# A change to a kernel

A Trainium2 kernel in Tile. Each change is traced through the code before it is run; then its result is given, and at the end why.

## The reference

~~~python
import numpy as np
import jax
import jax.numpy as jnp
def _softmax(x, axis=-1):
    return jax.nn.softmax(x, axis=axis)
def _gelu(x):
    return jax.nn.gelu(x, approximate=True)
def _silu(x):
    return jax.nn.silu(x)
def _sigmoid(x):
    return jax.nn.sigmoid(x)
def _layernorm(x, axis=-1, eps=1e-05):
    m = jnp.mean(x, axis=axis, keepdims=True)
    v = jnp.var(x, axis=axis, keepdims=True)
    return (x - m) / jnp.sqrt(v + eps)
def _scatter_add(tgt, idx, src, axis=0):
    return tgt.at[idx].add(src)
def _segment_sum(src, seg, n):
    return jax.ops.segment_sum(src, seg, n)
kernel_name = 'mk_gnn_preln_d2_gnn_r16_b816f7'
def setup_inputs(seed: int=0):
    np.random.seed(seed)
    _w = jnp.asarray
    def _rec_inputs():
        import jax
        import jax.numpy as jnp
        _gk = jax.random.key(seed)
        x = -0.000202 + 1 * jax.random.normal(jax.random.fold_in(_gk, 1), (6250, 128), jnp.float32)
        _s = jax.random.randint(jax.random.fold_in(_gk, 2), (100000,), 0, 6250, jnp.int32)
        _d = jax.random.randint(jax.random.fold_in(_gk, 3), (100000,), 0, 6250, jnp.int32)
        _loop = jnp.arange(6250, dtype=jnp.int32)
        src = jnp.concatenate([_s, _d, _loop])
        dst = jnp.concatenate([_d, _s, _loop])
        _o = jnp.argsort(dst, stable=True)
        src = src[_o]
        dst = dst[_o]
        return (x, src, dst)
    x, src, dst = _rec_inputs()
    def _L0_gnn_setup():
        import jax, jax.numpy as jnp
        import numpy as np
        N = 3125
        E = 50000
        D = 128
        L = 2
        EPS = 1e-05
        def _layer_norm(y, g, b):
            mu = jnp.mean(y, axis=-1, keepdims=True)
            var = jnp.mean((y - mu) ** 2, axis=-1, keepdims=True)
            return (y - mu) * jax.lax.rsqrt(var + EPS) * g + b
        key = jax.random.key(seed)
        ks = jax.random.split(key, 16)
        x = jax.random.normal(ks[0], (N, D), dtype=jnp.float32)
        edge_index = jax.random.randint(ks[1], (2, E), 0, N, dtype=jnp.int64)
        s = 1.0 / np.sqrt(D)
        s2 = 1.0 / np.sqrt(2 * D)
        return {'x': x, 'edge_index': edge_index, 'W_enc': jax.random.normal(ks[2], (D, D), jnp.float32) * s, 'b_enc': jnp.zeros((D,), jnp.float32), 'msg_W1': jax.random.normal(ks[3], (L, D, 2 * D), jnp.float32) * s2, 'msg_b1': jnp.zeros((L, D), jnp.float32), 'msg_W2': jax.random.normal(ks[4], (L, D, D), jnp.float32) * s, 'msg_b2': jnp.zeros((L, D), jnp.float32), 'upd_W': jax.random.normal(ks[5], (L, D, 2 * D), jnp.float32) * s2, 'upd_b': jnp.zeros((L, D), jnp.float32), 'ln_g': jnp.ones((L, D), jnp.float32), 'ln_b': jnp.zeros((L, D), jnp.float32), 'W_out': jax.random.normal(ks[6], (D, D), jnp.float32) * s, 'b_out': jnp.zeros((D,), jnp.float32)}
    _L0_gnn_all = _L0_gnn_setup()
    _L0_gnn_in = {k: v for k, v in _L0_gnn_all.items() if k in ('W_enc', 'b_enc', 'msg_W1', 'msg_b1', 'msg_W2', 'msg_b2', 'upd_W', 'upd_b', 'ln_g', 'ln_b', 'W_out', 'b_out')}
    del _L0_gnn_all
    def _L1_gnn_setup():
        import jax, jax.numpy as jnp
        import numpy as np
        NUM_LAYERS = 3
        HIDDEN = 128
        N_NODES = 3125
        N_EDGES = 37500
        key = jax.random.key(seed)
        ks = jax.random.split(key, 5)
        x = jax.random.normal(ks[0], (N_NODES, HIDDEN), dtype=jnp.float32)
        edge_index = jax.random.randint(ks[1], (2, N_EDGES), 0, N_NODES, dtype=jnp.int32)
        scale = 1.0 / np.sqrt(HIDDEN)
        Wl = jax.random.uniform(ks[2], (NUM_LAYERS, HIDDEN, HIDDEN), jnp.float32, -scale, scale)
        bl = jnp.zeros((NUM_LAYERS, HIDDEN), dtype=jnp.float32)
        Wr = jax.random.uniform(ks[3], (NUM_LAYERS, HIDDEN, HIDDEN), jnp.float32, -scale, scale)
        return {'x': x, 'edge_index': edge_index, 'Wl': Wl, 'bl': bl, 'Wr': Wr}
    _L1_gnn_all = _L1_gnn_setup()
    _L1_gnn_in = {k: v for k, v in _L1_gnn_all.items() if k in ('Wl', 'bl', 'Wr')}
    del _L1_gnn_all
    return {'x': x, 'src': src, 'dst': dst, 'L0_gnn_W_enc': _L0_gnn_in['W_enc'], 'L0_gnn_b_enc': _L0_gnn_in['b_enc'], 'L0_gnn_msg_W1': _L0_gnn_in['msg_W1'], 'L0_gnn_msg_b1': _L0_gnn_in['msg_b1'], 'L0_gnn_msg_W2': _L0_gnn_in['msg_W2'], 'L0_gnn_msg_b2': _L0_gnn_in['msg_b2'], 'L0_gnn_upd_W': _L0_gnn_in['upd_W'], 'L0_gnn_upd_b': _L0_gnn_in['upd_b'], 'L0_gnn_ln_g': _L0_gnn_in['ln_g'], 'L0_gnn_ln_b': _L0_gnn_in['ln_b'], 'L0_gnn_W_out': _L0_gnn_in['W_out'], 'L0_gnn_b_out': _L0_gnn_in['b_out'], 'L1_gnn_Wl': _L1_gnn_in['Wl'], 'L1_gnn_bl': _L1_gnn_in['bl'], 'L1_gnn_Wr': _L1_gnn_in['Wr']}
def reference(x, src, dst, L0_gnn_W_enc, L0_gnn_b_enc, L0_gnn_msg_W1, L0_gnn_msg_b1, L0_gnn_msg_W2, L0_gnn_msg_b2, L0_gnn_upd_W, L0_gnn_upd_b, L0_gnn_ln_g, L0_gnn_ln_b, L0_gnn_W_out, L0_gnn_b_out, L1_gnn_Wl, L1_gnn_bl, L1_gnn_Wr):
    import jax
    import jax.numpy as jnp
    def _L0_gnn_ref(x, edge_index, W_enc, b_enc, msg_W1, msg_b1, msg_W2, msg_b2, upd_W, upd_b, ln_g, ln_b, W_out, b_out):
        import jax, jax.numpy as jnp
        import numpy as np
        N = 3125
        E = 50000
        D = 128
        L = 2
        EPS = 1e-05
        def _layer_norm(y, g, b):
            mu = jnp.mean(y, axis=-1, keepdims=True)
            var = jnp.mean((y - mu) ** 2, axis=-1, keepdims=True)
            return (y - mu) * jax.lax.rsqrt(var + EPS) * g + b
        h = x @ W_enc.T + b_enc
        row, col = (edge_index[0], edge_index[1])
        n_layers = msg_W1.shape[0]
        for l in range(n_layers):
            m = jnp.concatenate([h[row], h[col]], axis=-1)
            m = jax.nn.relu(m @ msg_W1[l].T + msg_b1[l])
            m = m @ msg_W2[l].T + msg_b2[l]
            agg = jax.ops.segment_sum(m, col, num_segments=h.shape[0])
            upd = jnp.concatenate([h, agg], axis=-1) @ upd_W[l].T + upd_b[l]
            h = _layer_norm(h + upd, ln_g[l], ln_b[l])
        return h @ W_out.T + b_out
    def _L1_gnn_ref(x, edge_index, Wl, bl, Wr):
        import jax, jax.numpy as jnp
        import numpy as np
        NUM_LAYERS = 3
        HIDDEN = 128
        N_NODES = 3125
        N_EDGES = 37500
        src = edge_index[0]
        dst = edge_index[1]
        n = x.shape[0]
        deg = jax.ops.segment_sum(jnp.ones(src.shape[0], dtype=x.dtype), dst, num_segments=n)
        inv_deg = (1.0 / jnp.maximum(deg, 1.0))[:, None]
        h = x
        for i in range(NUM_LAYERS):
            agg = jax.ops.segment_sum(h[src], dst, num_segments=n) * inv_deg
            h = agg @ Wl[i].T + bl[i] + h @ Wr[i].T
            if i < NUM_LAYERS - 1:
                h = jax.nn.relu(h)
        return h
    edge_index = jnp.stack([src, dst])
    h = jnp.maximum(_layernorm(x, axis=-1), 0.0)
    x = x + _L0_gnn_ref(h, edge_index, L0_gnn_W_enc, L0_gnn_b_enc, L0_gnn_msg_W1, L0_gnn_msg_b1, L0_gnn_msg_W2, L0_gnn_msg_b2, L0_gnn_upd_W, L0_gnn_upd_b, L0_gnn_ln_g, L0_gnn_ln_b, L0_gnn_W_out, L0_gnn_b_out)
    h = jnp.maximum(_layernorm(x, axis=-1), 0.0)
    x = x + _L1_gnn_ref(h, edge_index, L1_gnn_Wl, L1_gnn_bl, L1_gnn_Wr)
    return x
_drawn_inputs = setup_inputs
def setup_inputs(seed=0):
    import zlib
    import numpy as np
    out = dict(_drawn_inputs(seed))
    spreads = {'L0_gnn_b_enc': (0.0, 0.1),
     'L0_gnn_msg_b1': (0.0, 0.1),
     'L0_gnn_msg_b2': (0.0, 0.1),
     'L0_gnn_upd_b': (0.0, 0.8),
     'L0_gnn_ln_g': (1.0, 0.2),
     'L0_gnn_ln_b': (0.0, 0.1),
     'L0_gnn_b_out': (0.0, 0.1),
     'L1_gnn_bl': (0.0, 0.1)}
    factors = {}
    for name, (base, spread) in spreads.items():
        noise = np.random.default_rng([zlib.crc32(name.encode()), seed]).standard_normal(out[name].shape)
        drawn = base * np.exp(spread * noise) if base else spread * noise
        out[name] = jnp.asarray(drawn.astype(out[name].dtype))
    for name, factor in factors.items():
        out[name] = (out[name] * factor).astype(out[name].dtype)
    return out
~~~

## The kernel

This version passes the check below.

~~~python
from contextlib import ExitStack
import concourse.bass as bass
import concourse.tile as tile
from concourse import mybir
from concourse._compat import with_exitstack
from concourse.bass import ds
from concourse.masks import make_identity
F32 = mybir.dt.float32
BF16 = mybir.dt.bfloat16
F32R = mybir.dt.float32r
U8 = mybir.dt.uint8
F16 = mybir.dt.float16
I32 = mybir.dt.int32
AF = mybir.ActivationFunctionType
OP = mybir.AluOpType
AX = mybir.AxisListType
PSUM = bass.MemoryType.PSUM
DRAM = bass.MemoryType.DRAM
D = 128
B = 128
C = 36
STEP = 16
G = 13
FAR = 8192
EPS = 1e-5
ENC, OUT = 0, 11
A1, B1, W2, UH, UA = ([1 + 5 * l + k for l in range(2)] for k in range(5))
WL, WR = ([12 + 2 * l + k for l in range(3)] for k in range(2))
W2R = [18, 19]
NW = 20
C_ENC, C_OUT = 0, 9
C_B2, C_UB, C_G, C_B = ([1 + 4 * l + k for l in range(2)] for k in range(4))
C_BL = [10, 11, 12]
NV = 13
R_B1, R_UB, R_OUT, R_BL = [0, 1], [2, 3], 4, [5, 6, 7]
NR = 8
@with_exitstack
def gnn_kernel(ctx: ExitStack, tc: tile.TileContext, x, src, dst, weights, columns, rows, out, edges):
    nc = tc.nc
    dram = ctx.enter_context(tc.tile_pool(name="dram", bufs=1, space=DRAM))
    const = ctx.enter_context(tc.tile_pool(name="const", bufs=1))
    ident = const.tile([D, D], F32, name="ident")
    make_identity(nc, ident)
    miss_i = const.tile([1, 1], I32, name="miss_i")
    fast(tc, dram, ident, miss_i, x, src, dst, weights, columns, rows, out, edges)
    tc.strict_bb_all_engine_barrier()
    missed = nc.values_load(miss_i[0:1, 0:1], min_val=0, max_val=1,
                            skip_runtime_bounds_check_because="a comparison's result")
    with tc.If(missed > 0):
        general(tc, dram, ident, x, src, dst, weights, columns, rows, out)
def fast(tc, dram, ident, miss_i, x, src, dst, weights, columns, rows, out, edges):
    nc = tc.nc
    N = x.shape[0]
    NB = N // B
    NK = NB + 1
    NOUT = out.shape[0]
    EP = dst.shape[1] * 128
    edg = dram.tile([EP, 4], F16, name="edg")
    cnt = dram.tile([NB, B, NB, B], U8, name="cnt")
    svd = dram.tile([NB, NK * 2, B], BF16, name="svd")
    ohd = dram.tile([NB, B, NK * B], BF16, name="ohd")
    x1d = dram.tile([N, D], F32, name="x1d")
    with ExitStack() as ctx:
        keep = ctx.enter_context(tc.tile_pool(name="keep", bufs=1))
        psum = ctx.enter_context(tc.tile_pool(name="psum", bufs=1, space=PSUM))
        def one_hots(to, v):
            n = v.shape[1] // 2
            nc.vector.tensor_tensor(to, v.rearrange("p (r e) -> p r e", e=2).unsqueeze(2).to_broadcast([B, n, B, 2]),
                                    iota_2.unsqueeze(1).to_broadcast([B, n, B, 2]), OP.is_equal)
        def bank(name="mm"):
            return psum.tile([B, 512], F32, name=name, bufs=3 if name == "pe" else 1)
        first = [ENC, A1[0], B1[0], A1[1], B1[1], OUT, WL[0], WR[0], WL[1], WR[1], WL[2], WR[2]]
        at = {k: i for i, k in enumerate(first)}
        wt = keep.tile([D, len(first), D], F32, name="wt")
        col = keep.tile([D, NV], F32, name="col")
        row = keep.tile([B, NR, D], F32, name="row")
        nc.sync.dma_start(col, columns)
        nc.sync.dma_start(row, rows.to_broadcast([B, NR, D]))
        for k, i in at.items():
            nc.sync.dma_start(wt[:, i, :], weights[:, k, :])
        ident_b = keep.tile([B, B], BF16, name="ident_b")
        nc.vector.tensor_copy(ident_b, ident)
        eps = keep.tile([B, 1], F32, name="eps")
        nc.vector.memset(eps, EPS)
        iota_f = keep.tile([B, B], F32, name="iota_f")
        nc.gpsimd.iota(iota_f, pattern=[[1, B]], base=1, channel_multiplier=0, allow_small_or_imprecise_dtypes=True)
        iota = keep.tile([B, B], F16, name="iota")
        nc.vector.tensor_copy(iota, iota_f)
        iota_2 = keep.tile([B, B, 2], F16, name="iota_2")
        nc.vector.tensor_copy(iota_2, iota_f.unsqueeze(2).to_broadcast([B, B, 2]))
        iota_ck = keep.tile([B, C, NB], F16, name="iota_ck")
        nc.vector.tensor_copy(iota_ck, iota_f[:, :NB].unsqueeze(1).to_broadcast([B, C, NB]))
        part = keep.tile([B, 1], F32, name="part")
        nc.gpsimd.iota(part, pattern=[[0, 1]], base=1, channel_multiplier=1, allow_small_or_imprecise_dtypes=True)
        before = keep.tile([B, B], F16, name="before")
        nc.vector.tensor_scalar(before, iota_f, part, None, op0=OP.is_gt)
        upto = keep.tile([B, B], F16, name="upto")
        nc.vector.tensor_scalar(upto, iota_f, part, -1.0, op0=OP.is_ge, op1=OP.mult)
        ones_f = keep.tile([B, B], F32, name="ones_f")
        nc.vector.memset(ones_f, 1.0)
        a3, h2 = [None, None], [None, None]
        right = ExitStack()
        a3[0] = right.enter_context(tc.tile_pool(name="a3_0", bufs=1, side="right")).tile([B, NB, 3, D], BF16, name="a3_0")
        hT = keep.tile([D, N], F32, name="hT")
        deg = keep.tile([B, NB], F32, name="deg")
        inv = keep.tile([B, NB], F32, name="inv")
        start_i = keep.tile([1, NB], I32, name="start_i")
        w2ua = keep.tile([D, 2, D], F32, name="w2ua")
        uh1 = keep.tile([D, 2, D], F32, name="uh1")
        b2ua = keep.tile([B, 2, D], F32, name="b2ua")
        with tc.tile_pool(name="pre", bufs=1) as pre:
            n = dst.shape[1]
            tab = pre.tile([128, n, 4], F16, name="tab")
            for k, e in ((1, dst), (0, src)):
                v = pre.tile([128, n], I32, name="v", bufs=2)
                nc.sync.dma_start(v, e)
                for j, (op, by) in enumerate(((OP.arith_shift_right, 7), (OP.bitwise_and, B - 1))):
                    q = pre.tile([128, n], I32, name="q", bufs=2)
                    nc.vector.tensor_scalar(q, v, by, None, op0=op)
                    nc.scalar.activation(tab[:, :, 2 * j + k], q, AF.Copy, bias=0.0 if (k, j) == (1, 0) else 1.0)
            nc.sync.dma_start(edg.rearrange("(p j) k -> p j k", p=128), tab)
            m = n // STEP
            smp = tab.rearrange("p (m s) k -> p m s k", s=STEP)[:, :, 0, 1]
            less = pre.tile([128, NB, m], F16, name="less")
            wno = pre.tile([128, NB], F16, name="wno")
            nc.vector.tensor_scalar_add(wno, iota_f[:, :NB], -1.0)
            nc.vector.tensor_tensor(less, smp.unsqueeze(1).to_broadcast([128, NB, m]),
                                    wno.unsqueeze(2).to_broadcast([128, NB, m]), OP.is_lt)
            tot = pre.tile([128, NB], F32, name="tot")
            nc.vector.tensor_reduce(tot, less, AX.X, OP.add)
            p = bank()
            nc.tensor.matmul(p[:, :NB], ones_f, tot, start=True, stop=True)
            st = pre.tile([1, NB], F32, name="st")
            nc.vector.tensor_scalar(st, p[0:1, :NB], float(STEP), -float(STEP), op0=OP.mult, op1=OP.add)
            nc.vector.tensor_scalar(st, st, 0.0, float(EP - C * 128), op0=OP.max, op1=OP.min)
            nc.vector.tensor_copy(start_i, st)
            uw = pre.tile([D, 3, 2, D], F32, name="uw")
            for l in range(2):
                for j, k in enumerate((W2R[l], UA[l], UH[l])):
                    nc.sync.dma_start(uw[:, j, l, :], weights[:, k, :])
                p = bank()
                nc.tensor.matmul(p[:, :D], uw[:, 0, l, :], uw[:, 1, l, :], start=True, stop=True)
                b2 = pre.tile([D, B], F32, name="b2")
                nc.vector.tensor_copy(b2, col[:, C_B2[l]:C_B2[l] + 1].to_broadcast([D, B]))
                nc.tensor.matmul(p[:, D:2 * D], b2, uw[:, 1, l, :], start=True, stop=True)
                nc.vector.tensor_copy(w2ua[:, l, :], p[:, :D])
                nc.vector.tensor_copy(b2ua[:, l, :], p[:, D:2 * D])
                nc.vector.tensor_add(uh1[:, l, :], uw[:, 2, l, :], ident)
        work = ctx.enter_context(tc.tile_pool(name="work", bufs=2))
        def split(to, p):
            r = work.tile([B, D], F32, name="rest")
            nc.scalar.copy(to[:, 0], p)
            nc.vector.tensor_tensor(r, p, to[:, 0], OP.subtract)
            nc.vector.tensor_copy(to[:, 1], r)
            nc.vector.tensor_tensor(to[:, 2], r, to[:, 1], OP.subtract)
        def normalized(y):
            s = work.tile([B, 6], F32, name="bn_s")
            nc.vector.bn_stats(s, y)
            a = work.tile([B, 2], F32, name="bn_a")
            nc.vector.bn_aggr(a, s)
            r = work.tile([B, 1], F32, name="bn_r")
            nc.scalar.activation(r, a[:, 1:2], AF.Sqrt, bias=eps)
            nc.vector.reciprocal(r, r)
            z = work.tile([B, D], F32, name="z")
            nc.vector.tensor_scalar(z, y, a[:, 0:1], r, op0=OP.subtract, op1=OP.mult)
            return z
        def nodes(w):
            return slice(w * B, (w + 1) * B)
        def source_rows(w, l, to):
            p = bank()
            nc.tensor.matmul(p[:, :D], hT[:, nodes(w)], wt[:, at[A1[l]], :], start=True, stop=True)
            split(to[:, w], p[:, :D])
        def target_rows(w, l):
            p = bank()
            nc.tensor.matmul(p[:, :D], hT[:, nodes(w)], wt[:, at[B1[l]], :], start=True, stop=True)
            b = work.tile([B, D], F32, name="b")
            nc.vector.tensor_add(b, p[:, :D], row[:, R_B1[l], :])
            t = work.tile([B, 3, D], BF16, name="b3")
            split(t, b)
            return t
        def mean_rows(w, l, u, to):
            nc.scalar.activation(to[:, w, 0, :], u, AF.Relu)
            nc.vector.scalar_tensor_tensor(to[:, w, 1, :], u, 0.0, to[:, w, 0, :].bitcast(F32),
                                           op0=OP.max, op1=OP.subtract)
            p = bank()
            nc.tensor.transpose(p[:, :B], u, ident)
            t = work.tile([D, B], F32, name="uT")
            nc.scalar.activation(t, p[:, :B], AF.Relu)
            yield
            q = bank()
            nc.tensor.matmul(q[:, :D], t, wt[:, at[WR[l]], :], start=True, stop=True)
            nc.vector.tensor_add(hT[:, nodes(w)], q[:, :D], row[:, R_BL[l], :])
            yield
        with tc.tile_pool(name="enc", bufs=2) as enc:
            for g in range(0, NB, 4):
                k = min(4, NB - g)
                xr = enc.tile([B, 4, D], F32, name="xr")
                nc.sync.dma_start(xr[:, :k, :], x[g * B:(g + k) * B, :].rearrange("(k p) f -> p k f", p=B))
                pz = bank("pe")
                for j in range(k):
                    nc.tensor.transpose(pz[:, j * B:(j + 1) * B], normalized(xr[:, j, :]), ident)
                zT = enc.tile([D, 4 * B], F32, name="zT")
                nc.scalar.activation(zT[:, :k * B], pz[:, :k * B], AF.Relu)
                ph = bank("pe")
                nc.tensor.matmul(ph[:, :k * B], wt[:, at[ENC], :], zT[:, :k * B], start=True, stop=True)
                nc.scalar.activation(hT[:, g * B:(g + k) * B], ph[:, :k * B], AF.Identity, bias=col[:, C_ENC:C_ENC + 1])
                for j in range(k):
                    source_rows(g + j, 0, a3[0])
        stage = ExitStack()
        both = stage.enter_context(tc.tile_pool(name="both", bufs=2))
        a3[1] = both.tile([B, NB, 3, D], BF16, name="a3_1", bufs=1)
        part_of = ExitStack()
        early = part_of.enter_context(tc.tile_pool(name="early", bufs=2))
        sv = {}
        def sort(w):
            first_edge = nc.values_load(start_i[0:1, w:w + 1], engines=[mybir.EngineType.SP], min_val=0,
                                        max_val=EP - C * 128, skip_runtime_bounds_check_because="clamped when computed")
            ed = early.tile([128, C, 4], F16, name="ed", bufs=3)
            nc.sync.dma_start(ed, edg[ds(first_edge, C * 128), :].rearrange("(p c) k -> p c k", c=C))
            yield
            key = early.tile([128, C], F16, name="key")
            nc.vector.scalar_tensor_tensor(key, ed[:, :, 1], float(w), ed[:, :, 0], op0=OP.is_equal, op1=OP.mult)
            H, Q = C // 2, C // 4
            oh = early.tile([128, C, NB], F16, name="oh", bufs=1)
            nc.vector.tensor_tensor(oh, key.unsqueeze(2).to_broadcast([128, C, NB]), iota_ck, OP.is_equal)
            yield
            half = early.tile([128, H, NB], F16, name="half", bufs=1)
            nc.vector.tensor_add(half, oh[:, :H], oh[:, H:])
            four = early.tile([128, 2, NB, Q + 1], F16, name="four", bufs=1)
            nc.vector.tensor_add(four[:, 0, :, 1:], half[:, :Q].rearrange("p c k -> p k c"), half[:, Q:].rearrange("p c k -> p k c"))
            tot = early.tile([128, NB], F16, name="tot")
            with nc.allow_low_precision("small integers"):
                nc.vector.tensor_reduce(tot, four[:, 0, :, 1:], AX.X, OP.add)
            yield
            pi = bank("so")
            nc.tensor.matmul(pi[:, :NB], before, tot, start=True, stop=False)
            nc.tensor.matmul(pi[:, 1:NB], upto, tot[:, :NB - 1], start=False, stop=True)
            nc.scalar.copy(four[:, 0, :, 0], pi[:, :NB])
            yield
            num, last = (four[:, x].rearrange("p k c -> p (k c)") for x in range(2))
            nc.vector.tensor_tensor_scan(last, num, num, 0.0, OP.add, OP.bypass)
            last = four[:, 1, :, 1:].rearrange("p k c -> p c k")
            upper = early.tile([128, H, NB], F16, name="upper", bufs=1)
            nc.scalar.copy(upper[:, Q:], last)
            nc.vector.tensor_sub(upper[:, :Q], last, half[:, Q:])
            yield
            run = early.tile([128, C, NB], F16, name="run", bufs=1)
            nc.vector.tensor_sub(run[:, :H], upper, oh[:, H:])
            nc.vector.tensor_mul(run[:, :H], run[:, :H], oh[:, :H])
            nc.vector.tensor_mul(run[:, H:], upper, oh[:, H:])
            yield
            rank = early.tile([128, C], F32, name="rank")
            nc.vector.tensor_reduce(rank, run, AX.X, OP.add)
            yield
            fit = early.tile([128, C], F16, name="fit")
            nc.vector.tensor_scalar(fit, rank, float(B), None, op0=OP.is_le)
            own = early.tile([128, C], F16, name="own")
            nc.vector.tensor_scalar(own, key, float(w + 1), None, op0=OP.is_equal)
            over = early.tile([128, C], F16, name="over")
            nc.vector.scalar_tensor_tensor(over, rank, float(B), own, op0=OP.is_gt, op1=OP.mult)
            place = early.tile([128, C], F16, name="place")
            nc.vector.scalar_tensor_tensor(place, over, 1.0 - B, rank, op0=OP.mult, op1=OP.add)
            yield
            pair = ed.bitcast(F32)[:, :, 1]
            v = early.tile([128, C, NK], F32, name="v", bufs=1)
            lo = early.tile([128, C], F32, name="lo")
            nc.vector.tensor_mul(lo, fit, pair)
            nc.vector.tensor_mul(v[:, :, NB], over, pair)
            nc.vector.tensor_tensor(v[:, :, :NB], oh, lo.unsqueeze(2).to_broadcast([128, C, NB]), OP.mult)
            halves = v.bitcast(F16)
            yield
            ps = bank("so")
            Q = 6
            picks = []
            for c in range(0, C, Q):
                picks.append(early.tile([128, Q // 2, B, 2], F16, name="pick", bufs=C // Q))
                one_hots(picks[-1], place[:, c:c + Q])
                if c % (2 * Q):
                    yield
            for c in range(C):
                nc.tensor.matmul(ps[:, :2 * NK], picks[c // Q][:, c % Q // 2, :, c % 2], halves[:, c, :],
                                 start=(c == 0), stop=(c == C - 1))
                if c % 12 == 11:
                    yield
            s = early.tile([B, 2, NK], F16, name="sv", bufs=3)
            nc.scalar.copy(s.rearrange("p k b -> p b k"), ps[:, :2 * NK].rearrange("p (b k) -> p b k", k=2))
            r = early.tile([B, 2 * NK], BF16, name="sv_b")
            nc.scalar.copy(r, ps[:, :2 * NK])
            yield
            pt = psum.tile([2 * NK, B], BF16, name="pt")
            nc.tensor.transpose(pt, r, ident_b)
            t = early.tile([2 * NK, B], BF16, name="sv_t")
            nc.scalar.copy(t, pt)
            nc.sync.dma_start(svd[w], t)
            sv[w] = s
            yield
        m_ring = [both.tile([B, 4, D + 1], F32, name=f"m{k}", bufs=1) for k in range(3)]
        for t in m_ring:
            nc.vector.memset(t[:, :, D:], 1.0)
        batches = [list(range(g, min(g + 4, NB))) for g in range(0, NB, 4)]
        batches[-1].append(NB)
        turn = [0]
        spread = {}
        def fetch(l, w, i):
            cols = batches[i]
            n, c0 = len(cols), cols[0]
            v = both.tile([B, 8, B], BF16, name="v_all", bufs=4)
            nc.sync.dma_start(v[:, :2 * n], svd[w:w + 1, 2 * c0:2 * (c0 + n), :].to_broadcast([B, 2 * n, B]))
            h = None
            if l == 1:
                h = late.tile([B, 4 * B], BF16, name="hd_b", bufs=4)
                nc.sync.dma_start(h[:, :n * B], ohd[w, :, c0 * B:(c0 + n) * B])
            spread[l, w, i] = v, h
        def node_hot(l, w, i):
            v, h = spread.pop((l, w, i))
            n = len(batches[i])
            t = both.tile([B, 4, 2, B], BF16, name="ot", bufs=4)
            nc.vector.tensor_scalar(t[:, :n].rearrange("p j k s -> p (j k) s"), v[:, :2 * n], part, None, op0=OP.is_equal)
            return t, h
        def hot_first(w, i):
            cols = batches[i]
            s, n, c0 = sv[w], len(cols), cols[0]
            hot = early.tile([B, 2, 2, B, 2], BF16, name="hot", bufs=3)
            for k in range(2):
                one_hots(hot[:, k, :n // 2], s[:, k, c0:c0 + n])
            t, _ = node_hot(0, w, i)
            hd = early.tile([B, 4, B], F32, name="hd", bufs=3)
            nc.scalar.copy(hd[:, :n].rearrange("p (r e) v -> p r e v", e=2), hot[:, 1, :n // 2].rearrange("p r v e -> p r e v"))
            nc.sync.dma_start(ohd[w, :, c0 * B:(c0 + n) * B], hot[:, 1, :n // 2].rearrange("p r v e -> p (r v e)"))
            return t, hd, hot
        def counts(w, i, hot, kept):
            cols = batches[i]
            n, c0 = len(cols), cols[0]
            pa = bank("pa")
            for j in range(n):
                nc.tensor.matmul(pa[:, j * B:(j + 1) * B], hot[:, 0, j // 2, :, j % 2], hot[:, 1, j // 2, :, j % 2], start=True, stop=True)
            ca = early.tile([B, 4, B], U8, name="ca", bufs=3)
            nc.scalar.copy(ca[:, :n], pa[:, :n * B].rearrange("p (j d) -> p j d", d=B))
            o = w - c0
            if 0 <= o < 4:
                kept.append(early.tile([B, B], F32, name="kept"))
                nc.scalar.copy(kept[0], pa[:, o * B:(o + 1) * B])
            blocks = min(n, NB - c0)
            for lo, hi in ((0, o), (o + 1, blocks)) if 0 <= o < 4 else ((0, blocks),):
                if lo < hi:
                    nc.sync.dma_start(cnt[w, :, c0 + lo:c0 + hi, :], ca[:, lo:hi])
            if cols[-1] == NB:
                c2 = early.tile([B, B], U8, name="c2")
                nc.vector.tensor_add(c2, kept[0], pa[:, (n - 1) * B:n * B])
                nc.sync.dma_start(cnt[w, :, w, :], c2)
        def hot_again(w, i):
            t, h = node_hot(1, w, i)
            n = len(batches[i])
            hd = late.tile([B, 4, B], F32R, name="hd_r", bufs=4)
            nc.scalar.copy(hd[:, :n].rearrange("p (r e) v -> p r e v", e=2),
                           h[:, :n * B].rearrange("p (r v e) -> p r e v", v=B, e=2))
            return t, hd, None
        def picked(w, l, cols, t, b3):
            n = len(cols)
            pe = bank("pe")
            for j, c in enumerate(cols):
                o = slice(j * D, (j + 1) * D)
                block = w if c == NB else c
                for k in range(3):
                    nc.tensor.matmul(pe[:, o], t[:, j, 0, :], a3[l][:, block, k, :], start=(k == 0), stop=False)
                for k in range(3):
                    nc.tensor.matmul(pe[:, o], t[:, j, 1, :], b3[:, k, :], start=False, stop=(k == 2))
            pe = pe[:, :n * D].rearrange("p (j f) -> p j f", f=D)
            if l == 0:
                m = m_ring[turn[0] % 3]
                turn[0] += 1
                nc.scalar.activation(m[:, :n, :D], pe, AF.Relu)
                return m
            m = late.tile([B, 4, 2, D], F32R, name="m_r", bufs=4)
            nc.scalar.activation(m[:, :n, 0, :], pe, AF.Relu)
            nc.vector.scalar_tensor_tensor(m[:, :n, 1, :], pe, 0.0, m[:, :n, 0, :].bitcast(F32),
                                           op0=OP.max, op1=OP.subtract)
            return m
        def summed(l, cols, m, hd, agg):
            F = 2 * D if l else D + 1
            for j, c in enumerate(cols):
                v = m[:, j].rearrange("p k f -> p (k f)") if l else m[:, j, :]
                nc.tensor.matmul(agg[:, :F], hd[:, j, :], v, start=(c == 0), stop=(c == NB))
        def update(w, l, agg):
            if l == 0:
                nc.vector.tensor_copy(deg[:, w:w + 1], agg[:, D:D + 1])
            else:
                xw = work.tile([B, D], F32, name="xw")
                nc.sync.dma_start(xw, x[nodes(w), :])
            s = work.tile([B, D], F32, name="agg_s")
            nc.scalar.copy(s, agg[:, :D])
            if l == 1:
                nc.vector.tensor_add(s, s, agg[:, D:2 * D])
            yield
            p = bank()
            nc.tensor.transpose(p[:, :B], s, ident)
            sT = work.tile([D, B], F32, name="agg_t")
            nc.scalar.copy(sT, p[:, :B])
            yield
            p = bank()
            nc.tensor.matmul(p[:, :D], sT, w2ua[:, l, :], start=True, stop=False)
            nc.tensor.matmul(p[:, :D], hT[:, nodes(w)], uh1[:, l, :], start=False, stop=True)
            y = work.tile([B, D], F32, name="y")
            nc.vector.scalar_tensor_tensor(y, b2ua[:, l, :], deg[:, w:w + 1], row[:, R_UB[l], :], op0=OP.mult, op1=OP.add)
            nc.vector.tensor_add(y, y, p[:, :D])
            z = normalized(y)
            yield
            p = bank()
            nc.tensor.transpose(p[:, :B], z, ident)
            nc.vector.tensor_scalar(hT[:, nodes(w)], p[:, :B], col[:, C_G[l]:C_G[l] + 1], col[:, C_B[l]:C_B[l] + 1],
                                    op0=OP.mult, op1=OP.add)
            yield
            if l == 0:
                source_rows(w, 1, a3[1])
                yield
                return
            p = bank()
            nc.tensor.matmul(p[:, :D], hT[:, nodes(w)], wt[:, at[OUT], :], start=True, stop=True)
            nc.vector.tensor_add(xw, xw, row[:, R_OUT, :])
            nc.vector.tensor_add(xw, xw, p[:, :D])
            nc.sync.dma_start(x1d[nodes(w), :], xw)
            z = normalized(xw)
            yield
            yield from mean_rows(w, 0, z, h2[0])
        behind = iter(())
        pending = []
        def settle(most):
            nonlocal behind
            while len(pending) > most:
                w, l, cols, m, hd, agg = pending.pop(0)
                if not agg:
                    agg.append(bank("agg"))
                summed(l, cols, m, hd, agg[0])
                if cols[-1] == NB:
                    for _ in behind:
                        pass
                    behind = update(w, l, agg[0])
                    next(behind)
        ahead = (None for w in range(NB) for _ in sort(w))
        while 0 not in sv:
            next(ahead)
        b3 = target_rows(0, 0)
        NI = len(batches)
        for l in range(2):
            if l == 1:
                part_of.close()
                right.close()
                h2[0] = ctx.enter_context(tc.tile_pool(name="h2_0", bufs=1, side="right")).tile(
                    [B, NB, 2, D], F32R, name="h2_0")
                late = part_of.enter_context(tc.tile_pool(name="late", bufs=2))
            def fetch_at(q):
                if q < NB * NI:
                    fetch(l, q // NI, q % NI)
            def hot_at(q):
                w, i = divmod(q, NI)
                if w == NB:
                    return None
                return hot_again(w, i) if l else hot_first(w, i)
            for q in range(3):
                fetch_at(q)
            hot = hot_at(0)
            for w in range(NB):
                agg, kept = [], []
                for i, cols in enumerate(batches):
                    q = w * NI + i
                    fetch_at(q + 3)
                    t, hd, h = hot
                    hot = hot_at(q + 1)
                    m = picked(w, l, cols, t, b3)
                    pending.append((w, l, cols, m, hd, agg))
                    settle(1 + l)
                    if l == 0:
                        counts(w, i, h, kept)
                    if i > l and (l or i % 2):
                        next(behind, None)
                    for _ in range(2 if i % 3 == 2 else 1):
                        next(ahead, None)
                    while i == NI - 4 and l == 0 and w + 1 < NB and w + 1 not in sv:
                        next(ahead)
                    if i == NI - 6 and (l, w) != (1, NB - 1):
                        b3_next = target_rows((w + 1) % NB, l + (w + 1) // NB)
                b3 = b3_next
        settle(0)
        nc.vector.tensor_scalar_max(inv, deg, 1.0)
        nc.vector.reciprocal(inv, inv)
        found = work.tile([B, 1], F32, name="found")
        nc.vector.tensor_reduce(found, deg, AX.X, OP.add)
        p = bank("so")
        nc.tensor.matmul(p[:, 0:1], ones_f, found, start=True, stop=True)
        nc.vector.tensor_scalar(found[0:1, :], p[0:1, 0:1], float(edges), None, op0=OP.not_equal)
        nc.vector.tensor_copy(miss_i, found[0:1, :])
        part_of.close()
        stage.close()
        h2[1] = ctx.enter_context(tc.tile_pool(name="h2_1", bufs=1, side="right")).tile([B, NB, 2, D], F32R, name="h2_1")
        mats = ctx.enter_context(tc.tile_pool(name="mats", bufs=3))
        R, K = 8, 4
        def averaged(l, g, n, p):
            s = work.tile([D, 4 * B], F32, name="sums")
            nc.scalar.copy(s[:, :n * B], p[:, :n * B])
            yield
            for j in range(n):
                w = g + j
                q = bank("pa")
                nc.tensor.matmul(q[:, :D], s[:, j * B:(j + 1) * B], wt[:, at[WL[l]], :], start=True, stop=True)
                u = work.tile([B, D], F32, name="u")
                nc.vector.scalar_tensor_tensor(u, q[:, :D], inv[:, w:w + 1], hT[:, nodes(w)], op0=OP.mult, op1=OP.add)
                if l < 2:
                    yield
                    yield from mean_rows(w, l + 1, u, h2[(l + 1) % 2])
                    continue
                xw = work.tile([B, D], F32, name="xw")
                nc.sync.dma_start(xw, x1d[nodes(w), :])
                nc.vector.tensor_add(u, u, xw)
                m = min(B, NOUT - w * B)
                nc.sync.dma_start(out[w * B:w * B + m, :], u[:m, :])
                yield
        turn = 0
        for l in range(3):
            for g in range(0, NB, 4):
                n = min(4, NB - g)
                p = bank("pe")
                for s in range(NB):
                    if s % R == 0:
                        r = min(R, NB - s)
                        c8 = mats.tile([B, 4, R, B], U8, name="c8")
                        nc.sync.dma_start(c8[:, :n, :r], cnt[g:g + n, :, s:s + r, :].rearrange("w p s d -> p w s d"))
                    if s % K == 0:
                        k = min(K, NB - s)
                        cf = mats.tile([B, K, 4, B], F32R, name="cf")
                        (nc.scalar.copy if turn % 2 else nc.vector.tensor_copy)(
                            cf[:, :k, :n].rearrange("p s w d -> p w s d"), c8[:, :n, s % R:s % R + k])
                        turn += 1
                    if s % 3 == 2:
                        next(behind, None)
                    for k in range(2):
                        nc.tensor.matmul(p[:, :n * B], h2[l % 2][:, s, k, :],
                                         cf[:, s % K, :n].rearrange("p w d -> p (w d)"),
                                         start=(s == 0 and k == 0), stop=(s == NB - 1 and k == 1))
                for _ in behind:
                    pass
                behind = averaged(l, g, n, p)
                next(behind, None)
        for _ in behind:
            pass
def general(tc, dram, ident, x, src, dst, weights, columns, rows, out):
    nc = tc.nc
    N = x.shape[0]
    NOUT = out.shape[0]
    NB = N // B
    NG = dst.shape[1] // G
    BC = 4
    FC = BC * B
    steps = [(b, min(BC, NB - b)) for b in range(0, NB, BC)]
    ctx = ExitStack()
    const = ctx.enter_context(tc.tile_pool(name="g_const", bufs=1))
    src_i = const.tile([B, NG * G], I32, name="src_i")
    dst_i = const.tile([B, NG * G], I32, name="dst_i")
    wt = const.tile([D, NW, D], F32, name="g_wt")
    col = const.tile([D, NV], F32, name="g_col")
    b1_row = const.tile([B, 2, D], F32, name="b1_row")
    nc.sync.dma_start(dst_i, dst)
    nc.sync.dma_start(src_i, src)
    nc.sync.dma_start(wt, weights)
    nc.sync.dma_start(col, columns)
    nc.sync.dma_start(b1_row, rows[:, R_B1[0]:R_B1[1] + 1, :].to_broadcast([B, 2, D]))
    mean_w = const.tile([D, D], F32, name="mean_w")
    nc.vector.memset(mean_w, 1.0 / D)
    ones = const.tile([B, D], F32, name="ones")
    nc.vector.memset(ones, 1.0)
    eps = const.tile([D, 1], F32, name="g_eps")
    nc.vector.memset(eps, EPS)
    iota = const.tile([B, FC], F32, name="g_iota")
    nc.gpsimd.iota(iota, pattern=[[1, FC]], base=0, channel_multiplier=0, allow_small_or_imprecise_dtypes=True)
    xT = const.tile([D, N], F32, name="g_xT")
    hT = const.tile([D, N], F32, name="g_hT")
    aggT = const.tile([D, N], F32, name="g_aggT")
    deg = const.tile([D, N], F32, name="g_deg")
    nc.vector.memset(deg, 0.0)
    tab_s = dram.tile([N, D], F32, name="tab_s")
    tab_d = dram.tile([N, D], F32, name="tab_d")
    def mm(psum, pairs, n):
        p = psum.tile([D, FC], F32, name="mm", bufs=4)
        for k, (w, r) in enumerate(pairs):
            nc.tensor.matmul(p[:, :n], w, r, start=(k == 0), stop=(k == len(pairs) - 1))
        return p[:, :n]
    def normalized(work, psum, y, n):
        d = work.tile([D, FC], F32, name="ln_d")
        s = work.tile([D, FC], F32, name="ln_s")
        nc.vector.tensor_sub(d[:, :n], y, mm(psum, [(mean_w, y)], n))
        nc.scalar.activation(s[:, :n], d[:, :n], AF.Square)
        v = mm(psum, [(mean_w, s[:, :n])], n)
        r = work.tile([D, FC], F32, name="ln_r")
        nc.scalar.activation(r[:, :n], v, AF.Sqrt, bias=eps)
        nc.vector.reciprocal(r[:, :n], r[:, :n])
        nc.vector.tensor_mul(d[:, :n], d[:, :n], r[:, :n])
        return d[:, :n]
    def table_rows(work, psum, b, nb, w0, nt, bias=None):
        p = psum.tile([B, BC, nt * D], F32, name="rows", bufs=2)
        r = work.tile([B, BC, nt * D], F32, name="rows_s")
        for k in range(nb):
            nc.tensor.matmul(p[:, k, :], hT[:, (b + k) * B:(b + k + 1) * B],
                             wt[:, w0:w0 + nt, :].rearrange("p t o -> p (t o)"), start=True, stop=True)
        nc.scalar.copy(r[:, :nb, :D], p[:, :nb, :D])
        nc.sync.dma_start(tab_s[b * B:(b + nb) * B, :].rearrange("(k p) f -> p k f", p=B), r[:, :nb, :D])
        if nt == 2:
            nc.vector.tensor_tensor(r[:, :nb, D:], p[:, :nb, D:],
                                    b1_row[:, bias:bias + 1, :].to_broadcast([B, nb, D]), OP.add)
            nc.sync.dma_start(tab_d[b * B:(b + nb) * B, :].rearrange("(k p) f -> p k f", p=B), r[:, :nb, D:])
    def dense(body):
        with tc.tile_pool(name="dense", bufs=2) as work, tc.tile_pool(name="dense_p", bufs=1, space=PSUM) as psum:
            for b, nb in steps:
                body(work, psum, b, nb, slice(b * B, (b + nb) * B), nb * B)
    def encode(work, psum, b, nb, c, n):
        xr = work.tile([B, BC, D], F32, name="g_xr")
        nc.sync.dma_start(xr[:, :nb, :], x[c, :].rearrange("(k p) f -> p k f", p=B))
        p = psum.tile([D, FC], F32, name="mm", bufs=4)
        for k in range(nb):
            nc.tensor.transpose(p[:, k * B:(k + 1) * B], xr[:, k, :], ident)
        nc.scalar.copy(xT[:, c], p[:, :n])
        z = normalized(work, psum, xT[:, c], n)
        nc.scalar.activation(z, z, AF.Relu)
        nc.vector.tensor_scalar(hT[:, c], mm(psum, [(wt[:, ENC, :], z)], n),
                                col[:, C_ENC:C_ENC + 1], None, op0=OP.add)
        table_rows(work, psum, b, nb, A1[0], 2, 0)
    def update(l):
        def body(work, psum, b, nb, c, n):
            t = work.tile([D, FC], F32, name="t")
            y = work.tile([D, FC], F32, name="g_y")
            nc.vector.scalar_tensor_tensor(t[:, :n], deg[:, c], col[:, C_B2[l]:C_B2[l] + 1],
                                           mm(psum, [(wt[:, W2[l], :], aggT[:, c])], n),
                                           op0=OP.mult, op1=OP.add)
            u = mm(psum, [(wt[:, UH[l], :], hT[:, c]), (wt[:, UA[l], :], t[:, :n])], n)
            nc.vector.scalar_tensor_tensor(y[:, :n], u, col[:, C_UB[l]:C_UB[l] + 1], hT[:, c],
                                           op0=OP.add, op1=OP.add)
            z = normalized(work, psum, y[:, :n], n)
            nc.vector.tensor_scalar(hT[:, c], z, col[:, C_G[l]:C_G[l] + 1], col[:, C_B[l]:C_B[l] + 1],
                                    op0=OP.mult, op1=OP.add)
            if l == 0:
                table_rows(work, psum, b, nb, A1[1], 2, 1)
                return
            nc.vector.scalar_tensor_tensor(xT[:, c], mm(psum, [(wt[:, OUT, :], hT[:, c])], n),
                                           col[:, C_OUT:C_OUT + 1], xT[:, c], op0=OP.add, op1=OP.add)
            z = normalized(work, psum, xT[:, c], n)
            nc.scalar.activation(hT[:, c], z, AF.Relu)
            table_rows(work, psum, b, nb, WL[0], 1)
            nc.vector.tensor_scalar_max(deg[:, c], deg[:, c], 1.0)
            nc.vector.reciprocal(deg[:, c], deg[:, c])
        return body
    def average(l):
        def body(work, psum, b, nb, c, n):
            u = work.tile([D, FC], F32, name="g_u")
            nc.vector.tensor_mul(u[:, :n], aggT[:, c], deg[:, c])
            p = mm(psum, [(wt[:, WR[l], :], hT[:, c])], n)
            nc.vector.scalar_tensor_tensor(u[:, :n], p, col[:, C_BL[l]:C_BL[l] + 1], u[:, :n],
                                           op0=OP.add, op1=OP.add)
            if l < 2:
                nc.scalar.activation(hT[:, c], u[:, :n], AF.Relu)
                table_rows(work, psum, b, nb, WL[l + 1], 1)
                return
            nc.vector.tensor_add(u[:, :n], u[:, :n], xT[:, c])
            p = psum.tile([B, BC, D], F32, name="rows", bufs=2)
            r = work.tile([B, BC, D], F32, name="rows_s")
            for k in range(nb):
                nc.tensor.transpose(p[:, k, :], u[:, k * B:(k + 1) * B], ident)
            nc.scalar.copy(r[:, :nb, :], p[:, :nb, :])
            for k in range(nb):
                m = min(B, NOUT - (b + k) * B)
                nc.sync.dma_start(out[(b + k) * B:(b + k) * B + m, :], r[:m, k, :])
        return body
    def gather(to, table, idx, j):
        nc.gpsimd.indirect_dma_start(out=to[:, j * D:(j + 1) * D], out_offset=None, in_=table[:, :],
                                     in_offset=bass.IndirectOffsetOnAxis(ap=idx, axis=0))
    def sums(with_targets, count=False):
        nc.vector.memset(aggT, 0.0)
        with tc.tile_pool(name="any", bufs=2) as work, tc.tile_pool(name="any_p", bufs=2, space=PSUM) as psum:
            with tc.For_i(0, NG, 1) as g:
                si = work.tile([B, G], I32, name="si")
                nc.vector.tensor_copy(si, src_i[:, ds(g * G, G)])
                di = work.tile([B, G], I32, name="di")
                nc.vector.tensor_copy(di, dst_i[:, ds(g * G, G)])
                m = work.tile([B, G * D], F32, name="m", bufs=1)
                for j in range(G):
                    gather(m, tab_s, si[:, j:j + 1], j)
                if with_targets:
                    t = work.tile([B, G * D], F32, name="t", bufs=1)
                    ci = work.tile([B, G], I32, name="ci")
                    nc.vector.tensor_scalar_min(ci, di, float(N - 1))
                    for j in range(G):
                        gather(t, tab_d, ci[:, j:j + 1], j)
                    nc.vector.tensor_add(m, m, t)
                    nc.scalar.activation(m, m, AF.Relu)
                df = work.tile([B, G], F32, name="df")
                nc.vector.tensor_copy(df, di)
                for b, nb in steps:
                    n, c = nb * B, slice(b * B, (b + nb) * B)
                    off = work.tile([B, G], F32, name="off")
                    nc.vector.tensor_scalar_add(off, df, float(-b * B))
                    ps = psum.tile([D, FC], F32, name="ps")
                    pd = psum.tile([D, FC], F32, name="pd") if count else None
                    for j in range(G):
                        hot = work.tile([B, FC], F32, name="g_hot", bufs=4)
                        nc.vector.tensor_scalar(hot[:, :n], iota[:, :n], off[:, j:j + 1], None, op0=OP.is_equal)
                        first, last = j == 0, j == G - 1
                        nc.tensor.matmul(ps[:, :n], m[:, j * D:(j + 1) * D], hot[:, :n], start=first, stop=last)
                        if count:
                            nc.tensor.matmul(pd[:, :n], ones, hot[:, :n], start=first, stop=last)
                    nc.vector.tensor_add(aggT[:, c], aggT[:, c], ps[:, :n])
                    if count:
                        nc.vector.tensor_add(deg[:, c], deg[:, c], pd[:, :n])
    with ctx:
        dense(encode)
        for l in range(2):
            sums(True, count=(l == 0))
            dense(update(l))
        for l in range(3):
            sums(False)
            dense(average(l))
def kernel(x, src, dst, L0_gnn_W_enc, L0_gnn_b_enc, L0_gnn_msg_W1, L0_gnn_msg_b1, L0_gnn_msg_W2, L0_gnn_msg_b2,
           L0_gnn_upd_W, L0_gnn_upd_b, L0_gnn_ln_g, L0_gnn_ln_b, L0_gnn_W_out, L0_gnn_b_out,
           L1_gnn_Wl, L1_gnn_bl, L1_gnn_Wr):
    import numpy as np
    import concourse.bacc as bacc
    from concourse.bass_utils import run_bass_kernel_spmd
    def padded(e, fill):
        e = np.asarray(e)
        return np.concatenate([e, np.full(-len(e) % (128 * STEP * G), fill, e.dtype)]).reshape(128, -1)
    x = np.asarray(x)
    w1, uw = np.asarray(L0_gnn_msg_W1), np.asarray(L0_gnn_upd_W)
    weights, columns = [L0_gnn_W_enc], [L0_gnn_b_enc]
    for l in range(2):
        weights += [w1[l, :, :D], w1[l, :, D:], L0_gnn_msg_W2[l], uw[l, :, :D], uw[l, :, D:]]
        columns += [L0_gnn_msg_b2[l], L0_gnn_upd_b[l], L0_gnn_ln_g[l], L0_gnn_ln_b[l]]
    weights.append(L0_gnn_W_out)
    columns.append(L0_gnn_b_out)
    for l in range(3):
        weights += [L1_gnn_Wl[l], L1_gnn_Wr[l]]
        columns.append(L1_gnn_bl[l])
    weights += [np.asarray(L0_gnn_msg_W2[l]).T for l in range(2)]
    rows = [L0_gnn_msg_b1[0], L0_gnn_msg_b1[1], L0_gnn_upd_b[0], L0_gnn_upd_b[1], L0_gnn_b_out, *L1_gnn_bl]
    arrays = {
        "x": np.concatenate([x, np.zeros((-len(x) % B, D), x.dtype)]),
        "src": padded(src, 0),
        "dst": padded(dst, FAR),
        "weights": np.ascontiguousarray(np.stack([np.asarray(w) for w in weights]).transpose(2, 0, 1)),
        "columns": np.ascontiguousarray(np.stack([np.asarray(c) for c in columns]).transpose(1, 0)),
        "rows": np.stack([np.asarray(r) for r in rows])[None],
    }
    nc = bacc.Bacc("TRN2", target_bir_lowering=False, num_devices=1)
    args = [nc.dram_tensor(f"in_{k}", a.shape, mybir.dt.from_np(a.dtype), kind="ExternalInput").ap()
            for k, a in arrays.items()]
    out = nc.dram_tensor("out", x.shape, F32, kind="ExternalOutput").ap()
    with tile.TileContext(nc) as tc:
        gnn_kernel(tc, *args, out, len(np.asarray(src)))
    r = run_bass_kernel_spmd(nc, [{f"in_{k}": a for k, a in arrays.items()}], core_ids=[0])
    return r.results[0]["out"]
~~~

## The check

Each version is built for the chip and then run in the instruction-level simulator with its race detector on. The run must end, and the outputs must be finite and agree with the reference within bounds. A version can fail by a data race, a semaphore race, a deadlock, NaN or inf, wrong values, a read of memory that it has not written, or a refusal by the build. The simulator fills memory that was never written with NaN and refuses most reads of bytes that still belong to an earlier tile. Tile gives a tile its slot at its first write; tiles of one tag take their slots in the order in which the code first writes them, while other ready work may be reordered; a deadlock over slots is found when the kernel is built. The race detector takes semaphore waits and drains, with what follows from them, as order. Queue order serves between TensorE's matmuls and transposes, except in the row-tile case below; on another engine it does not order a compute instruction's write after an earlier compute instruction's read, whatever the distance. It also counts as data races, when nothing orders them, two engines on one PSUM bank and 32-partition quadrant, reads included; two matmuls from different row tiles of one tiling mode into one bank and quadrant; and two Pool instructions in which different Q7 cores both read or both write the same 16 partitions, the cores being counted from each operand's start partition. A wait on an engine's compute instruction covers its earlier compute instructions. Most reads of SBUF or PSUM bytes last written under another tensor's name are refused, padding included.

## Change 1, to the kernel above

~~~diff
--- before.py
+++ after.py
@@ -68,7 +68,7 @@
             nc.vector.tensor_tensor(to, v.rearrange("p (r e) -> p r e", e=2).unsqueeze(2).to_broadcast([B, n, B, 2]),
                                     iota_2.unsqueeze(1).to_broadcast([B, n, B, 2]), OP.is_equal)
         def bank(name="mm"):
-            return psum.tile([B, 512], F32, name=name, bufs=3 if name == "pe" else 1)
+            return psum.tile([B, 512], F32, name=name, bufs={"pe": 3, "mm": 2}.get(name, 1))
         first = [ENC, A1[0], B1[0], A1[1], B1[1], OUT, WL[0], WR[0], WL[1], WR[1], WL[2], WR[2]]
         at = {k: i for i, k in enumerate(first)}
         wt = keep.tile([D, len(first), D], F32, name="wt")
@@ -78,8 +78,6 @@
         nc.sync.dma_start(row, rows.to_broadcast([B, NR, D]))
         for k, i in at.items():
             nc.sync.dma_start(wt[:, i, :], weights[:, k, :])
-        ident_b = keep.tile([B, B], BF16, name="ident_b")
-        nc.vector.tensor_copy(ident_b, ident)
         eps = keep.tile([B, 1], F32, name="eps")
         nc.vector.memset(eps, EPS)
         iota_f = keep.tile([B, B], F32, name="iota_f")
@@ -284,13 +282,13 @@
                     yield
             s = early.tile([B, 2, NK], F16, name="sv", bufs=3)
             nc.scalar.copy(s.rearrange("p k b -> p b k"), ps[:, :2 * NK].rearrange("p (b k) -> p b k", k=2))
-            r = early.tile([B, 2 * NK], BF16, name="sv_b")
+            r = early.tile([B, 2 * NK], F32, name="sv_f")
             nc.scalar.copy(r, ps[:, :2 * NK])
             yield
-            pt = psum.tile([2 * NK, B], BF16, name="pt")
-            nc.tensor.transpose(pt, r, ident_b)
+            pt = bank()
+            nc.tensor.transpose(pt[:2 * NK, :B], r, ident)
             t = early.tile([2 * NK, B], BF16, name="sv_t")
-            nc.scalar.copy(t, pt)
+            nc.scalar.copy(t, pt[:2 * NK, :B])
             nc.sync.dma_start(svd[w], t)
             sv[w] = s
             yield
@@ -324,7 +322,7 @@
             for k in range(2):
                 one_hots(hot[:, k, :n // 2], s[:, k, c0:c0 + n])
             t, _ = node_hot(0, w, i)
-            hd = early.tile([B, 4, B], F32, name="hd", bufs=3)
+            hd = early.tile([B, 4, B], F32, name="hd", bufs=4)
             nc.scalar.copy(hd[:, :n].rearrange("p (r e) v -> p r e v", e=2), hot[:, 1, :n // 2].rearrange("p r v e -> p r e v"))
             nc.sync.dma_start(ohd[w, :, c0 * B:(c0 + n) * B], hot[:, 1, :n // 2].rearrange("p r v e -> p (r v e)"))
             return t, hd, hot
@@ -453,19 +451,20 @@
                     fetch(l, q // NI, q % NI)
             def hot_at(q):
                 w, i = divmod(q, NI)
-                if w == NB:
+                if w >= NB:
                     return None
                 return hot_again(w, i) if l else hot_first(w, i)
-            for q in range(3):
+            A = 2 - l
+            for q in range(A + 2):
                 fetch_at(q)
-            hot = hot_at(0)
+            hots = [hot_at(q) for q in range(A)]
             for w in range(NB):
                 agg, kept = [], []
                 for i, cols in enumerate(batches):
                     q = w * NI + i
-                    fetch_at(q + 3)
-                    t, hd, h = hot
-                    hot = hot_at(q + 1)
+                    fetch_at(q + A + 2)
+                    hots.append(hot_at(q + A))
+                    t, hd, h = hots.pop(0)
                     m = picked(w, l, cols, t, b3)
                     pending.append((w, l, cols, m, hd, agg))
                     settle(1 + l)
~~~

### Trace

1. The diff, in order.
- `bank`: tag "mm" goes from 1 to 2 PSUM slots; "pe" stays at 3.
- `ident_b` and its copy disappear (256 B in `keep`).
- `sort`: `sv_b` (BF16) becomes `sv_f` (F32). The `pt` tag disappears; the transpose goes into `bank()`, slice `[:2*NK, :B]`, with `ident`.
- `hd` goes from 3 to 4 slots.
- `hot_at` tests `w >= NB`.
- A lookahead `A = 2 - l` is added: the prologue fetches A+2 items and builds A hots, and the loop calls `fetch_at(q + A + 2)` and `hot_at(q + A)`. In layer 0, fetches move from q+3 to q+4 and hots from q+1 to q+2.

2. PSUM banks. Before: pe 3, mm 1, so 1, pa 1, agg 1, pt 1 = 8. After: pe 3, mm 2, so 1, pa 1, agg 1 = 8. The Trainium skill's PSUM page gives 8 banks per partition, so the count fits exactly.

3. Can the shared "mm" tag deadlock over slots? In `sort`, `pt = bank()` is filled by the transpose and read by `nc.scalar.copy(t, pt[:2 * NK, :B])` with no yield between. `mean_rows` reads its `p` before its yield. `update` finishes each of its `p` tiles before yielding. `target_rows` and `source_rows` run straight through. Each mm tile has its last reader written before another generator can ask for a slot, so no cycle arises.

4. The new transpose. NK = 50, so `r` is [128, 100] F32, and the output is 100 partitions by 128 F32 = 512 B in one bank. Input, output and `ident` are all F32. `ident` has 128 rows and is written by `make_identity`. `t` is a [100, 128] BF16 tile; the values are integers up to 128, exact in BF16. No remaining line names `ident_b`. This place is sound.

5. SBUF in layer 0, bytes per partition. `ident` and `keep` come to about 45,384 before. The two a3 tables are 2 × 37,632 = 75,264. `work` is about 14,928. `both` is 6,192 + 8,192 + 8,192 = 22,576. `early` is about 47,932: picks 9,216, `v` 7,200, `oh` and `run` 3,528 each, `half` and `upper` 1,764 each, `four` 1,960, `hot` 6,144, `hd` 6,144, `ca` 1,536, `kept` 1,024, `ed` 864, and the small tiles. Sum 206,084. The change adds 2,048 + 400 − 256 = 2,192, giving 208,276. The usable SBUF is about 208 KiB, leaving about 4.7 KB. Rounding a few dozen small tiles up to 32 B costs under about 1 KB, so it fits.

6. Ring lifetimes in layer 0 at trip q.
- `hot` (3 slots): q+2 is made while q and q+1 live. The slot comes from q−1, whose `counts` is already written.
- `hd` (4 slots): `settle(1)` leaves q−1 pending when q+2 is made, so q−1, q, q+1, q+2 make 4. The slot of q−2 was released by `summed` in trip q−1.
- `ot` (4 slots): 3 live.
- `v_all` (4 slots): the prologue fetches 0..3 and consumes 0 and 1. Trip 0 fetches 4 into slot 0, already read. At trip q, items q+2, q+3, q+4 are live.
No slot is overcommitted.

7. The tail and layer 1. At q = NB·NI − 1, `hot_at(q + 2)` has w = 49, i = 1, so it returns None. With A = 1, layer 1 has the old distances, q+3 and q+1. Leftover None entries are not consumed. These bounds hold.

8. Does the earlier fetch still follow the write of its data? `fetch(0, w, i)` reads `svd[w:w + 1, ...]`; `sort(w)` writes it with `nc.sync.dma_start(svd[w], t)`, just before `sv[w] = s`. `batches` has 13 entries: [0..3] through [44..47], then [48, 49]. So NI = 13, and `while i == NI - 4` fires at i = 9, at the end of that trip. Formerly q+3 first crossed into row w+1 at i = 10, after the forcing. Now q+4 crosses at i = 9, and `fetch_at(q + A + 2)` stands at the start of that trip.

9. Might ordinary `next(ahead)` calls have finished the sort by then? Count the yields of `sort`: after `ed`, `oh`, `tot`, the `four` copy, `upper`, `run`, `rank`, `place` and `halves`, 9. In the picks loop c = 6, 18, 30 yield, making 12. In the matmul loop c = 11, 23, 35 yield, making 15. After `sv_f`, 16. After `sv[w] = s`, 17. The svd write therefore belongs to the 17th advance.

10. First row. The initial while spends exactly 17 advances and writes `svd[0]`. In w = 0, trips 0..8 give 9 + 3 = 12 advances (two each at i = 2, 5, 8). At i = 9, q = 9 and `fetch_at(13)` becomes `fetch(0, 1, 0)`, reading `svd[1:2, 0:8, :]`. Only 12 of 17 advances of `sort(1)` have been traced, so `svd[1]` has no writer yet. The trip's end makes advances 13 to 17 and writes it, after the read.

11. Middle and last rows. Trips 10, 11, 12 give 1 + 2 + 1 = 4 advances into the next sort. Row 1 then stands at 4 + 12 = 16 at the start of i = 9, one short of the write. Its trip-9 advance is the 17th, and the same balance repeats up to w = 47. At w = 48 the fetch index is out of range and is skipped. Only batch 0 of each next row is premature; batch 1 is fetched at i = 10.

12. Could dependency tracking repair this? Tile orders accesses by their order in the code: the read of `svd[1]` comes first, so the later write is made to wait for it, not the reverse. `svd` is a fresh DRAM tile. Only `svd[0]`, at other addresses, was written. The DMA therefore reads bytes of row 1 that nothing has written.

13. What follows downstream? The bytes are NaN fill. `is_equal` against `part` would give zeros in `ot`, so the eventual symptom without a memory check would be missing edges and finite wrong sums. The unwritten read precedes that. `hot_first` reads `sv[w+1]` at i = 11, after the forced sort, so no lookup fails at build.

14. Ranking. Slots, banks, space and the transpose hold. The fetch of `svd[w+1]` ahead of its write is fixed by the code order, present on every schedule, and first met at w = 0, i = 9. The forecast is a read of never-written memory; NaN on the way or wrong values are secondary ways the same fault could be reported.

Verdict before the run: it reads memory that it has not written, or goes out of bounds (chance of passing: 3 in 100).

### Result

The version produced NaN or inf.

~~~text
NonfiniteError: svd_68 has 131072 nan elements, 100%
~~~

## Trying a fix

Step 10 found it: svd_68 is `svd`, and 131072 = 128 × 8 × 128 is the broadcast read in `fetch(0, 1, 0)`, wholly unwritten. The repair can finish `sort(w + 1)` by the end of trip 8; moving the forcing loop there keeps the longer lookahead and mends every row.

~~~diff
--- before.py
+++ after.py
@@ -475,5 +475,5 @@
                     for _ in range(2 if i % 3 == 2 else 1):
                         next(ahead, None)
-                    while i == NI - 4 and l == 0 and w + 1 < NB and w + 1 not in sv:
+                    while i == NI - 5 and l == 0 and w + 1 < NB and w + 1 not in sv:
                         next(ahead)
                     if i == NI - 6 and (l, w) != (1, NB - 1):
~~~

Forced at i = 8, `svd[w + 1]` is written before the fetch at i = 9. Later rows make 5 advances in trips 9 to 12 and 12 in trips 0 to 8, exactly 17. At most three `sv` tiles are needed, and sorts still run one at a time; no space is added. The remaining risk is a second fault, in the shared "mm" banks or the longer `hd` lifetimes, that the unwritten read hid; the slot counts speak against it. Chance of passing: 90 in 100.

The patched version passed the check.

The run confirms that `NI - 5` removes the unwritten read and that no second fault stood behind it; the patched version was not run on a chip. It cures the fault and keeps the longer lookahead. It gives up one trip of spread for `sort(1)`: five advances are forced at the end of trip 8. Later rows reach 17 by ordinary advances. Fetching layer 0 at q+3 is another place to mend, at the cost of part of the change.

## Why change 1 failed

A tile in DRAM gets its order from the order of the code: a read traced before its write is never made to wait for it. This comes from how Tile records accesses. Before the change, the forcing at the end of trip 9 came just before the first crossing fetch, at the start of trip 10. A chip would be harmed too: the DMA would read whatever DRAM held and give batch 0 of each next row wrong node indices (not run).

The trace in hindsight. The cause reached is the real one. Steps 8 to 11 decided it, and their counts hold. Step 14 named the never-written read and allowed NaN as the way it might be reported, which is what the run showed.

Step 5 is false at "come to about 45,384": `ident`, `miss_i` and `keep` add up to 512 + 4 + 45,136 = 45,652 bytes. The new total is therefore 208,544, and about 4,300 bytes remain before padding, not "about 4.7 KB". The conclusion that it fits stands.

The failing run settled the build doubts of steps 2, 3 and 5, since the program reached simulation. The pass of the patched version bears out steps 4, 6 and 7 as far as the check reaches.

To carry over. When a prefetch distance grows in a software pipeline whose producer is a generator forced at a fixed trip, recompute the first trip at which the fetch crosses into the next row. Check, by counting advances, that the write still comes before that fetch in code order, whether ordinary advances or the forcing line reach it.
